# A change to a kernel

A Trainium2 kernel in raw Bass. Each change is traced through the code before it is run; then its result is given, and at the end why.

## The inputs

From the reference program:

~~~python
kernel_name = 'mk_vit_tower_cls_d2_tok_img1024_r4_108501'
~~~

The reference program's inputs, by name, type and shape:

~~~text
x: float32 [8, 1, 512, 256]
cls_tok: float32 [1, 1, 256]
L0_tok_w_qkv: float32 [768, 256]
L0_tok_b_qkv: float32 [768]
L0_tok_w_out: float32 [256, 256]
L0_tok_b_out: float32 [256]
L0_attn_W_alpha_w: float32 [256, 256]
L0_attn_W_alpha_b: float32 [256]
L0_attn_W_B_w: float32 [256, 256]
L0_attn_W_B_b: float32 [256]
L0_attn_W_C_w: float32 [256, 256]
L0_attn_W_C_b: float32 [256]
L0_attn_D_param: float32 [256]
L0_attn_ln_w: float32 [256]
L0_attn_ln_b: float32 [256]
L0_ffn_w1: float32 [1024, 256]
L0_ffn_conv_w: float32 [1024, 1, 3]
L0_ffn_conv_b: float32 [1024]
L0_ffn_w2: float32 [256, 1024]
L1_attn_W_in: float32 [1024, 256]
L1_attn_conv_w: float32 [512, 1, 4]
L1_attn_conv_b: float32 [512]
L1_attn_A_log: float32 [512, 16]
L1_attn_W_dt: float32 [512, 64]
L1_attn_b_dt: float32 [512]
L1_attn_W_B: float32 [16, 256]
L1_attn_W_C: float32 [16, 256]
L1_attn_W_out: float32 [256, 512]
L1_ffn_w_gate: float32 [1024, 256]
L1_ffn_w_up: float32 [1024, 256]
L1_ffn_w_down: float32 [256, 1024]
~~~

## The kernel

This version passes the check below. Parts that the changes do not touch are left out, as marked.

~~~python
from contextlib import ExitStack
import numpy as np
import concourse.bass as bass
from concourse import mybir
F32 = mybir.dt.float32
BF16 = mybir.dt.bfloat16
ALU = mybir.AluOpType
ACT = mybir.ActivationFunctionType
AX_X = mybir.AxisListType.X
RADD = bass.bass_isa.ReduceOp.add
B, S, D = 8, 512, 256
T = S + 1
P = 128
KT = D // P
H, HD = 16, 16
HG = 4
NG = H // HG
QT = S // P
HID = 1024
HT = HID // P
DI, NS, DTR = 512, 16, 64
DT = DI // P
PAIR = 2
# ... lines 24 to 29 left out
BANK = 512
ROWS_MAX = 6 * HD
KROWS = ROWS_MAX + 3
# ... lines 33 to 36 left out
for _name, _k in (("bq", 2), ("bk", 2), ("bo", 2), ("lnw", 2), ("lnb", 2), ("ba", 2), ("bB", 2), ("bC", 2),
                  ("Dp", 2), ("cls", 2), ("cw", 3 * HT), ("cb", HT), ("mw", 4 * DT), ("mb", DT), ("bdt", DT),
                  ("alog", DT * NS)):
# ... lines 40 to 46 stand in the diff
POOL_G = (0, 2, 3, 5, 6)
PE_CONV = (1, 2, 4, 7)
CONV_LAG = 3
# ... lines 50 to 52 left out
def tile_count(shared, p, c):
    mine = [k for k in range(HT) if (k in shared) == (c in shared)]
    return p * len(mine) + mine.index(c) + 1
Q_STEPS = (3, 3, 4, 5)
# ... lines 57 to 62 stand in the diff
        for p in range(PAIR):
            order.extend((n, p) for n in names)
    def ln(q):
# ... lines 66 to 80 left out
    for s in range(PAIR * HT + CONV_LAG):
        if s < PAIR * HT:
            order.append((f"f{s % HT}", s // HT))
        if s >= CONV_LAG and (s - CONV_LAG) % HT in PE_CONV:
            order.append((f"v{(s - CONV_LAG) % HT}c", (s - CONV_LAG) // HT))
# ... lines 86 to 95 stand in the diff
    ln(4)
    quantiser(2)
    each(*GU_ORDER)
# ... lines 99 to 101 left out
FILLS = {}
for _i, _f in enumerate(plan_fills()):
    if _f:
        FILLS[_f] = (_i % 4, sum(1 for _s, _ in FILLS.values() if _s == _i % 4))
# ... lines 106 to 112 left out
TAIL_DVE = 2
TAIL_ORDER = (2, 0, 3, 1)
def plan_units():
    u = []
    for s in range(STEPS):
        for t in range(QT):
            if s < HEADS:
                u.append(("S", s, t))
            if t == M_TILE and s % HG == 0 and 0 < s <= HEADS:
                u.append(("M", s // HG - 1))
        if s in (O_STEP, O_STEP + 1):
            u.append(("O", 0, s - O_STEP))
# ... lines 125 to 131 stand in the diff
        signals = []
        def signal(name):
            signals.append(ctx.enter_context(nc.semaphore(name)))
            return signals[-1]
        wq = sb("wq", [P, KT, D]); wk = sb("wk", [P, KT, D]); wv = sb("wv", [P, KT, D])
        bv = sb("bv", [P, D])
        wo = sb("wo", [P, NG, D])
        wa = sb("wa", [P, KT, D]); wB = sb("wB", [P, KT, D]); wC = sb("wC", [P, KT, D])
        w1 = sb("w1", [P, KT, HID], BF16); w2 = sb("w2", [P, HT, D], BF16)
# ... lines 141 to 153 stand in the diff
        ident = sb("ident", [P, P])
        mean_w = sb("mean_w", [P, P])
        eps = sb("eps", [P, 1]); eps_sq = sb("eps_sq", [P, 1])
        wsum = sb("wsum", [P, 8]); wtot = sb("wtot", [P, 8]); wscale = sb("wscale", [P, 8])
        winv = sb("winv", [P, 8])
        tok = sb("tok", [P, PAIR, 5, len(CHUNKS)])
        hres = sb("hres", [P, PAIR, KT, T])
        onorm = sb("onorm", [P, NG, S])
# ... lines 162 to 168 stand in the diff
        qkf = big[:, 0:PAIR * 4 * S].rearrange("p (b t q) -> p b t q", b=PAIR, t=4)
        mb = mid[:, 0:H * S].bitcast(BF16)
        q_stack = mb[:, 0:H * S].rearrange("p (h q) -> p h q", h=H)
# ... lines 172 to 177 left out
        W8 = HT * T + 8
# ... lines 179 to 186 left out
        def pad_columns(p):
            o = p * 2 * W8
# ... lines 189 to 202 stand in the diff
        def mid1(p, n):
            o = p * 4 * DT * T + n * T
            return mid[:, o:o + T]
        def mid4(p, n):
            o = p * 4 * DT * T + n * DT * T
            return mid[:, o:o + DT * T].rearrange("p (c t) -> p c t", c=DT)
# ... lines 209 to 213 left out
            return onorm[:, :, :].rearrange("p g q -> p (g q)")[:, o * P:(o + 1) * P]
        W4 = DT * S
# ... lines 216 to 227 stand in the diff
        def slot(name, p, rows=P):
            s, _ = FILLS[name, p]
            o = s * 2 * BANK + BANK - SPLIT
            return psum[0:rows, o:o + T]
# ... lines 232 to 241 left out
        def st_unit(v):
            o = (3 + 2 * (v % 2)) * BANK
# ... lines 244 to 253 stand in the diff
            ctx.enter_context(nc.semaphore(f"{n}_done")) for n in ("pe", "act", "dve", "pool"))
        weights_in = ctx.enter_context(nc.semaphore("weights_in"))
        raw_in = ctx.enter_context(nc.semaphore("raw_in"))
        setup_pool = ctx.enter_context(nc.semaphore("setup_pool"))
        setup_dve = ctx.enter_context(nc.semaphore("setup_dve"))
# ... lines 259 to 288 left out
        ln_normed = signal("ln_normed")
# ... lines 290 to 311 left out
        h_ready = signal("h_ready")
        m_tap0 = signal("m_tap0")
# ... lines 314 to 336 stand in the diff
        y_tail = signal("y_tail")
        scanned = signal("scanned")
        hc_ready = signal("hc_ready")
# ... lines 340 to 355 left out
        def col(name, k=0):
            return vec[:, VEC[name] + k:VEC[name] + k + 1]
        def q_of(q, p):
            return q * PAIR + p + 1
# ... lines 360 to 367 left out
        readers = {}
        for p in range(PAIR):
# ... lines 370 to 386 left out
            for c in range(HT):
                if c in PE_CONV:
                    readers[f"v{c}c", p] = (f_silu, HT * p + c + 1)
                readers[f"f{c}", p] = (f_copied if c in POOL_F else f_dve, tile_count(POOL_F, p, c))
                readers[f"G{c}", p] = (g_copied if c in POOL_G else g_dve, tile_count(POOL_G, p, c))
# ... lines 392 to 400 stand in the diff
            eng.wait_ge(full[s], n + 1)
        block = ctx.enter_context(nc.Block())
        @block.sync
        def _(sp):
            def load_x(turn):
                for p in range(PAIR):
                    sp.dma_start(xin[:, p], x[turn * PAIR + p].rearrange("k p q -> p k q")).then_inc(x_in[p], 16)
# ... lines 408 to 419 left out
            def turn(i, last):
                def stack_tile(t):
                    def rows(dst, slots, k, part):
# ... lines 423 to 453 left out
                for g in range(NGRP):
                    stack_max(g)
                    if 1 <= g <= NG:
                        if g == 1:
                            sp.wait_ge(parts_stored, 16)
# ... lines 459 to 464 stand in the diff
                for p in range(PAIR):
                    sp.wait_ge(h_ready, 2 * PAIR + 2 * p + 2)
                    sp.dma_start(out[i * PAIR + p].rearrange("k p t -> p k t"), hres[:, p]).then_inc(stored, 16)
                for done in (pe_done, act_done, dve_done, pool_done):
                    sp.wait_ge(done, i + 1)
                if not last:
                    sp.nop(nofuse=True)
                    sp.sem_clear(signal_range)
# ... lines 473 to 478 left out
        def _(pe):
# ... lines 480 to 482 left out
            with pe.Fori(0, TURNS) as i:
                pe.wait_ge(turn_start, i + 1)
                pe.nop(nofuse=True)
                def slot_free(name, p):
                    s, n = FILLS[name, p]
                    if n:
                        sig, k = readers[in_slot[s, n - 1]]
                        pe.wait_ge(sig, k)
                def fill(name, p, products, rows=P):
                    slot_free(name, p)
                    o = slot(name, p, rows)
                    for a, b in ((0, SPLIT), (SPLIT, T)):
                        for n, (lhs, rhs) in enumerate(products):
                            mm = nc.tensor.matmul(o[:, a:b], lhs, rhs[:, a:b], start=(n == 0),
                                                  stop=(n == len(products) - 1))
                    mm.then_inc(full[FILLS[name, p][0]], 1)
# ... lines 499 to 504 left out
                def convolve(p, c):
                    slot_free(f"v{c}c", p)
                    o, f = slot(f"v{c}c", p), padded(p, c)
                    for a, b in ((0, SPLIT), (SPLIT, T)):
                        for k in range(3):
                            mm = nc.tensor.matmul(o[:, a:b], tap(c, k), f[:, a + k:b + k], start=(k == 0), stop=(k == 2))
# ... lines 511 to 581 left out
                    nc.tensor.matmul(unit(("S", h, t)), q_stack[0:ROWS_MAX, h % H, t * P:(t + 1) * P],
                                                  k_stack[0:ROWS_MAX, h % H, :], start=True, stop=True).then_inc(
                                                      unit_full, 1)
# ... lines 585 to 665 left out
                for p in range(PAIR):
                    pe.wait_ge(q_ready, q_of(1, p))
                    for c in range(KT):
# ... lines 669 to 704 stand in the diff
                    if n == 0 and k:
                        pe.wait_ge(gated, k // NS)
                    for c in range(DT):
# ... lines 708 to 723 stand in the diff
                    fill(f"w{c}", p, [(wout[:, k, c * P:(c + 1) * P], mid4(p, 0)[:, k]) for k in range(DT)])
                project(0, 0)
                for n, c in enumerate(TAIL_ORDER):
                    if c < TAIL_DVE:
                        pe.wait_ge(tail_pool, c + 1)
                    else:
# ... lines 730 to 738 stand in the diff
                project(1, 1)
                layer_norm(4, lambda p: hres[:, p])
                token_maxima(2)
                token_rows(2)
                for p in range(PAIR):
                    pe.wait_ge(q_ready, q_of(2, p))
                    for name in GU_ORDER:
                        wt, c = (wg if name[0] == "G" else wu), int(name[1])
# ... lines 747 to 760 left out
        def _(act):
            def run(o, a, func, **kw):
                return nc.scalar.activation(o, a, func, **kw)
            def load_ln_exp():
                nc.scalar.preload_act_table_set("natural_log_exp_and_others")
# ... lines 766 to 769 left out
            with act.Fori(0, TURNS) as i:
# ... lines 771 to 805 left out
                for s in range(LAG_ST, STEPS + 2):
                    h = s - LAG_ST
                    r, k = divmod(s - LAG_PV - HG + 1, HG)
                    for u in range(2):
                        v = 2 * h + u
                        if h < HEADS:
# ... lines 812 to 816 left out
                            run(probs[:, h // HG % 2, h % HG, 2 * u:2 * u + 2], st_unit(v), ACT.Exp,
                                               scale=HD ** -0.5).then_inc(probs_ready, 1)
# ... lines 819 to 832 left out
                for p in range(PAIR):
                    act.wait_ge(ln_normed, q_of(0, p))
                    for c in range(KT):
                        run(mid2(p, 1)[:, c], mid2(p, 1)[:, c], ACT.Identity, bias=col("lnb", c),
                                      scale=col("lnw", c)).then_inc(affine, 1)
# ... lines 838 to 850 left out
                for s in range(PAIR * HT + 5):
# ... lines 852 to 856 left out
                    if 0 <= p < PAIR and c not in PE_CONV:
                        act.wait_ge(f_pool if c in POOL_F else f_dve, tile_count(POOL_F, p, c))
                        run(big8(p, 1)[:, c], big8(p, 0)[:, c], ACT.Identity, bias=col("cb", c),
                                     scale=col("cw", 3 * c + 1)).then_inc(f_mid, 1)
                    p, c = divmod(s - 5, HT)
                    if 0 <= p < PAIR and c in PE_CONV:
                        wait_full(act, f"v{c}c", p)
                        run(big8(p, 1)[:, c], slot(f"v{c}c", p), ACT.Silu, bias=col("cb", c)).then_inc(f_silu, 1)
                    elif 0 <= p < PAIR:
                        act.wait_ge(f_tap2, tile_count(PE_CONV, p, c))
                        run(big8(p, 1)[:, c], big8(p, 1)[:, c], ACT.Silu).then_inc(f_silu, 1)
# ... lines 868 to 932 stand in the diff
                for s in range(PAIR * HT + 2):
                    p, c = divmod(s, HT)
                    if s < PAIR * HT and c in POOL_G:
                        wait_full(act, f"G{c}", p)
                        run(big8(p, 0)[:, c], slot(f"G{c}", p), ACT.Copy).then_inc(g_copied, 1)
# ... lines 938 to 946 left out
        def _(dve):
            V = nc.vector
            def affine2(o, a, s1, s2, op0, op1=ALU.bypass):
                return V.tensor_scalar(o, a, s1, s2, op0, op1)
            def over_channels(row, tiles=KT):
                return row.unsqueeze(1).broadcast_to([P, tiles, T])
            V.memset(eps[:, :], EPS).then_inc(setup_dve, 1)
            V.memset(eps_sq[:, :], EPS * EPS).then_inc(setup_dve, 1)
            V.memset(mean_w[:, :], 1.0 / D).then_inc(setup_dve, 1)
            V.memset(wsum[:, :], 0.0).then_inc(setup_dve, 1)
# ... lines 957 to 963 stand in the diff
            dve.wait_ge(setup_dve, done)
            for n, raw in enumerate(raws):
                V.tensor_reduce(wsum[:, n:n + 1], raw, AX_X, ALU.add, apply_absolute_value=True).then_inc(setup_dve, 1)
                done += 1
            dve.wait_ge(setup_pool, SETUP_POOL + 1)
            affine2(wscale[:, :], wtot[:, :], 1.0 / (HID * D), 1e-5, ALU.mult, ALU.max).then_inc(setup_dve, 1)
            done += 1
            dve.wait_ge(setup_dve, done)
# ... lines 972 to 990 left out
            with dve.Fori(0, TURNS) as i:
# ... lines 992 to 1092 left out
                    V.tensor_reduce(negmax[:, h // HG % 2, k:k + 1], unit(("S", h, t)), AX_X, ALU.max,
                                    negate=True).then_inc(unit_free, 1)
# ... lines 1095 to 1153 left out
                for s in range(PAIR * HT + 4):
# ... lines 1155 to 1160 left out
                    if 0 <= p < PAIR and c not in PE_CONV:
                        hd, acc = big8(p, 0)[:, c], big8(p, 1)[:, c]
# ... lines 1163 to 1166 left out
                    if 0 <= p < PAIR and c not in PE_CONV:
                        hd, acc = big8(p, 0)[:, c], big8(p, 1)[:, c]
# ... lines 1169 to 1179 left out
                scales(1, 1)
                round_tiles(1, 0)
                scale_tiles(1, 1)
# ... lines 1183 to 1245 stand in the diff
                for p in range(PAIR):
                    V.tensor_tensor(bxc0[:, p], first[:, p, 0:NS], first[:, p, NS:2 * NS], ALU.mult).then_inc(
                        first_state, 1)
# ... lines 1249 to 1254 stand in the diff
                    V.tensor_tensor(b0[:, p], x0.unsqueeze(1).broadcast_to([P, NS, DT]),
                                    first[:, p, 0:NS].unsqueeze(2).broadcast_to([P, NS, DT]), ALU.mult).then_inc(
                                        first_state, 1)
                    V.scalar_tensor_tensor(out=mid4(p, 0)[:, :, 0], in0=x0, scalar=s0[:, p:p + 1],
                                           in1=mid4(p, 1)[:, :, 0], op0=ALU.mult, op1=ALU.mult).then_inc(first_state, 1)
# ... lines 1260 to 1312 left out
                dve.drain().then_inc(dve_done, 1)
        @block.gpsimd
# ... lines 1315 to 1328 stand in the diff
            with pool.Fori(0, TURNS) as i:
                pool.wait_ge(turn_start, i + 1)
                pool.nop(nofuse=True)
                G.memset(k_stack[ROWS_MAX:KROWS, :, :], 1.0).then_inc(pads, 1)
                pool.wait_ge(pads, 1)
                G.memset(vaug[:, :, :, :, HD:32].rearrange("p b k h e -> p (b k h) e"), 1.0).then_inc(pads, 1)
# ... lines 1335 to 1358 left out
                for p in range(PAIR):
                    pool.wait_ge(rows_copied, 2 * q_of(0, p))
                    for c in POOL_F:
                        pool.wait_ge(f_copied, tile_count(POOL_F, p, c))
                        G.tensor_tensor(big8(p, 0)[:, c], big8(p, 0)[:, c], mid1(p, 9), ALU.mult).then_inc(f_pool, 1)
                for p in range(PAIR):
                    pool.wait_ge(rows_copied, 2 * q_of(1, p) - 1)
                    G.tensor_tensor(
                        big8(p, 0)[:, DVE_TILES:], big8(p, 1)[:, DVE_TILES:],
                        mid1(p, 8).unsqueeze(1).broadcast_to([P, HT - DVE_TILES, T]), ALU.mult).then_inc(pool_scaled, 1)
                for p in range(PAIR):
# ... lines 1370 to 1387 stand in the diff
                spread_pool(0)
# ... lines 1389 to 1395 stand in the diff
                        hc_ready, 1)
# ... lines 1397 to 1403 stand in the diff
                    G.tensor_tensor(st(1, k)[:, c], st(0, k)[:, c], c_row(k), ALU.mult).then_inc(tail_pool, 1)
                for p in range(PAIR):
                    pool.wait_ge(rows_copied, 2 * q_of(2, p))
                    for c in POOL_G:
                        pool.wait_ge(g_copied, tile_count(POOL_G, p, c))
                        G.tensor_tensor(big8(p, 0)[:, c], big8(p, 0)[:, c], mid1(p, 9), ALU.mult).then_inc(g_pool, 1)
                for p in range(PAIR):
                    pool.wait_ge(rows_copied, 2 * q_of(3, p) - 1)
# ... lines 1412 to 1418 left out
def kernel(**inputs):
# ... lines 1420 to 1431 left out
    wB, wC = a["L1_attn_W_B"], a["L1_attn_W_C"]
# ... lines 1433 to 1445 left out
    ws = {
        "w1": a["L0_ffn_w1"].T, "w2": a["L0_ffn_w2"].T, "wg": a["L1_ffn_w_gate"].T, "wu": a["L1_ffn_w_up"].T,
        "wd": a["L1_ffn_w_down"].T,
        "wq": by_feature(qkv[:, 0]).T, "wk": by_feature(qkv[:, 1]).T, "wv": qkv[:, 2].reshape(D, D).T,
# ... lines 1450 to 1456 stand in the diff
    nc = _bacc.Bacc("TRN2", target_bir_lowering=False, num_devices=1)
    arrays = {"in_x": _np.ascontiguousarray(a["x"].reshape(B, S, KT, P).transpose(0, 2, 3, 1))}
    x = nc.dram_tensor("in_x", (B, KT, P, S), F32, kind="ExternalInput").ap()
    w = {}
    for name in _WEIGHTS:
# ... lines 1462 to 1469 stand in the diff
~~~

## The check

Each version is built for the chip and then run in the instruction-level simulator with its race detector on. The run must end, and the outputs must be finite and agree with the reference within bounds. A version can fail by a data race, a semaphore race, a deadlock, NaN or inf, wrong values, a read of memory that it has not written, or a refusal by the build. The simulator fills memory that was never written with NaN and refuses most reads of bytes that still belong to an earlier tile. The race detector takes semaphore waits and drains, with what follows from them, as order. Queue order serves between TensorE's matmuls and transposes, except in the row-tile case below; on another engine it does not order a compute instruction's write after an earlier compute instruction's read, whatever the distance. It also counts as data races, when nothing orders them, two engines on one PSUM bank and 32-partition quadrant, reads included; two matmuls from different row tiles of one tiling mode into one bank and quadrant; and two Pool instructions in which different Q7 cores both read or both write the same 16 partitions, the cores being counted from each operand's start partition. A wait on an engine's compute instruction covers its earlier compute instructions. Most reads of SBUF or PSUM bytes last written under another tensor's name are refused, padding included.

## Change 1, to the kernel above

~~~diff
--- before.py
+++ after.py
@@ -40,7 +40,7 @@
     VEC[_name] = _n
     _n += _k
 NVEC = _n
-SETUP_POOL = 6
+SETUP_POOL = 2
 SETUP_DVE = 6 + 5 + 2 + 15 + 1
 DVE_TILES = 5
 POOL_F = (1, 2, 4, 5, 7)
@@ -57,6 +57,11 @@
 QK_ORDER = ("q0", "k0", "q1", "k1")
 QK_PLACE = (0, 2, 1, 3)
 GU_ORDER = ["G0", "G1"] + [n for c in range(HT - 2) for n in (f"G{c + 2}", f"U{c}")] + [f"U{HT - 2}", f"U{HT - 1}"]
+MAMBA_FILLS = [(f"d{c}", 0) for c in range(DT)] + [("x0", 0), ("x1", 0)] + [(f"d{c}", 1) for c in range(DT)] \
+    + [("x2", 0), ("x3", 0), ("bc", 0), ("bc", 1), ("x0", 1), ("x1", 1), ("z0", 0), ("z1", 0), ("x2", 1), ("x3", 1),
+       ("z2", 0), ("z3", 0)]
+Z_STEPS = (3, 6, 9, 12)
+ROWS = 4
 def plan_fills():
     order = []
     def each(*names):
@@ -86,10 +91,7 @@
     quantiser(1)
     each("g0", "g1")
     ln(3)
-    each(*[f"d{c}" for c in range(DT)])
-    each("bc")
-    each(*[f"x{c}" for c in range(DT)])
-    each(*[f"z{c}" for c in range(DT)])
+    order.extend(MAMBA_FILLS)
     while len(order) % 4 != 2:
         order.append(None)
     each("w0", "w1")
@@ -125,7 +127,7 @@
     u += [("O", 1, 0), ("O", 1, 1)]
     return u
 UNITS = {k: i for i, k in enumerate(plan_units())}
-def build(nc, x, w, scratch, out):
+def build(nc, x, w, scratch, bc_dram, out):
     with ExitStack() as ctx:
         def sb(name, shape, dt=F32):
             return ctx.enter_context(nc.sbuf_tensor(name, shape, dt))
@@ -141,13 +143,12 @@
         wg = sb("wg", [P, KT, HID], BF16); wu = sb("wu", [P, KT, HID], BF16); wd = sb("wd", [P, HT, D], BF16)
         wx = sb("wx", [P, KT, DI]); wz = sb("wz", [P, KT, DI])
         wdt = sb("wdt", [P, DI])
-        wbc = sb("wbc", [P, KT, 96])
+        wbc = sb("wbc", [P, KT, 2 * NS])
         wout = sb("wout", [P, DT, D])
         vec = sb("vec", [P, NVEC])
         aneg = sb("aneg", [P, DT * NS])
-        sel = sb("sel", [96, 32], BF16)
-        ones96 = sb("ones96", [96, P], BF16)
-        bc0 = sb("bc0", [96, PAIR, 32], BF16)
+        ones32 = sb("ones32", [2 * NS, P])
+        bc0 = sb("bc0", [2 * NS, PAIR, 2 * NS])
         first = sb("first", [P, PAIR, 32])
         b0 = sb("b0", [P, PAIR, NS, DT])
         bxc0 = sb("bxc0", [P, PAIR, NS]); s0 = sb("s0", [P, PAIR])
@@ -162,7 +163,6 @@
         osb = sb("osb", [P, S]); lsum = sb("lsum", [P, S])
         negmax = sb("negmax", [P, 2, HG * QT])
         nm_rows = sb("nm_rows", [HG * QT, 3, P], BF16)
-        bcp = sb("bcp", [96, PAIR, T + 1], BF16)
         big = sb("big", [P, 2 * (2 * HT * T + 16)])
         mid = sb("mid", [P, PAIR * 4 * DT * T])
         probs = big[:, 0:2 * HG * QT * S].rearrange("p (b j k q) -> p b j k q", b=2, j=HG, k=QT)
@@ -189,14 +189,16 @@
             return big[:, o:o + HT * (T + 1)].rearrange("p (c t) -> p c t", c=HT)[:, :, 0:1], \
                 big[:, o + HT * (T + 1):o + HT * (T + 1) + 1]
         def big_un(p):
-            o = p * 2 * W8
+            o = (0, 2 * W8 + DT * T)[p]
             return big[:, o:o + KT * T].rearrange("p (c t) -> p c t", c=KT)
         def big_sq(p):
-            o = p * 2 * W8 + KT * T
+            o = (KT * T, 2 * W8 + 2 * DT * T + KT * T)[p]
             return big[:, o:o + KT * T].rearrange("p (c t) -> p c t", c=KT)
         def big4(p, n):
-            o = p * 2 * W8 + 2 * KT * T + n * DT * T
+            o = (2 * KT * T + n * DT * T, 2 * W8 + n * (DT * T + KT * T))[p]
             return big[:, o:o + DT * T].rearrange("p (c t) -> p c t", c=DT)
+        def bc_rows(p):
+            return big_sq(p)[0:2 * NS, 0]
         def mid2(p, n):
             o = p * 4 * DT * T + n * KT * T
             return mid[:, o:o + KT * T].rearrange("p (c t) -> p c t", c=KT)
@@ -216,12 +218,13 @@
         def st(n, i):
             o = (0, 3)[n] * W4 + i % (3, 2)[n] * W4
             return big[:, o:o + W4].rearrange("p (c t) -> p c t", c=DT)
-        def c_row(i):
-            o = 5 * W4 + (i % 2) * S
+        def row(n):
+            o = big.shape[1] - 10 * S + n * S
             return big[:, o:o + S]
-        def b_row(i):
-            o = 5 * W4 + 2 * S + (i % 2) * S
-            return big[:, o:o + S]
+        def b_row(k):
+            return row((6, 7, 0, 1)[k % ROWS])
+        def c_row(k):
+            return row((8, 9, 2, 3)[k % ROWS])
         def b_dve(k):
             return DT - 1 - k % 2
         psum = ctx.enter_context(nc.psum_tensor("psum", [P, 8 * BANK], F32))
@@ -244,10 +247,9 @@
             return psum[:, o:o + 2 * BANK].rearrange("p (k q) -> p k q", k=2)
         pv_bank = psum[:, 7 * BANK:8 * BANK]
         y_psum = psum[:, 0:4 * BANK].rearrange("p (c t) -> p c t", c=DT)
-        c_psum = psum[:, 6 * BANK:7 * BANK]
-        b_psum = psum[:, 7 * BANK:8 * BANK]
+        z_psum = psum[:, 7 * BANK:8 * BANK]
         def a_psum(j):
-            o = (4 + j % 2) * BANK
+            o = (4 + j % 3) * BANK
             return psum[:, o:o + BANK]
         turn_start = ctx.enter_context(nc.semaphore("turn_start"))
         pe_done, act_done, dve_done, pool_done = (
@@ -314,23 +316,26 @@
         m_tap = signal("m_tap")
         m_silu = signal("m_silu")
         z_silu = signal("z_silu")
-        bc_split = signal("bc_split")
+        z_first = signal("z_first")
+        z_full = signal("z_full")
+        z_raw = signal("z_raw")
+        z_late = signal("z_late")
+        bc_copied = signal("bc_copied")
+        bc_stored = [signal(f"bc_stored{p}") for p in range(PAIR)]
+        b_in = [signal(f"b_in{n}") for n in range(ROWS)]
+        c_in = [signal(f"c_in{n}") for n in range(ROWS)]
         sp_pre = signal("sp_pre")
         sp_act = signal("sp_act")
         sp_round = signal("sp_round")
         sp_sum = signal("sp_sum")
         dt_ready = signal("dt_ready")
         dtx_ready = signal("dtx_ready")
-        b_spread = signal("b_spread")
-        c_spread = signal("c_spread")
         bc_first = signal("bc_first")
         first_full = signal("first_full")
         first_copied = signal("first_copied")
         first_state = signal("first_state")
         decay = signal("decay")
-        c_copied = signal("c_copied")
         b_used = signal("b_used")
-        b_copied = signal("b_copied")
         b_pool = signal("b_pool")
         tail_pool = signal("tail_pool")
         tail_dve = signal("tail_dve")
@@ -392,9 +397,9 @@
                 readers[f"U{c}", p] = (prod, HT * p + c + 1)
             for c in range(DT):
                 readers[f"x{c}", p] = (m_tap, 3 * (DT * p + c) + 3)
-                readers[f"z{c}", p] = (z_silu, DT * p + c + 1)
+                readers[f"z{c}", p] = (z_silu, c + 1)
                 readers[f"d{c}", p] = (sp_pre, DT * p + c + 1)
-            readers["bc", p] = (bc_split, 6 * p + 2)
+            readers["bc", p] = (bc_copied, p + 1)
         in_slot = {place: key for key, place in FILLS.items()}
         def wait_full(eng, name, p):
             s, n = FILLS[name, p]
@@ -459,6 +464,24 @@
                         sp.wait_ge(st_full, 2 * HG * g)
                         stack_quarter(g - 1, q_stack, Q_PARTS, 0)
                         stack_quarter(g - 1, k_stack, K_PARTS, 2)
+                for p in range(PAIR):
+                    sp.wait_ge(bc_copied, p + 1)
+                    sp.dma_start(bc_dram[p], bc_rows(p)).then_inc(bc_stored[p], 16)
+                for k in range(PAIR * NS):
+                    p, n = divmod(k, NS)
+                    if k == 0:
+                        sp.wait_ge(bc_stored[0], 16)
+                    if k == 2:
+                        sp.wait_ge(bc_stored[1], 16)
+                        sp.wait_ge(dt_ready, PAIR)
+                    if k >= ROWS:
+                        sp.wait_ge(b_used, k - ROWS + 1)
+                        sp.wait_ge(b_pool, k - ROWS + 1)
+                    sp.dma_start(b_row(k), bc_dram[p, n:n + 1, 1:T].broadcast_to([P, S])).then_inc(b_in[k % ROWS], 16)
+                    if k >= ROWS:
+                        sp.wait_ge(hc_ready, k - ROWS + 1)
+                    sp.dma_start(c_row(k), bc_dram[p, NS + n:NS + n + 1, 1:T].broadcast_to([P, S])).then_inc(
+                        c_in[k % ROWS], 16)
                 if not last:
                     sp.wait_ge(q_ready, 4 * PAIR)
                     load_x(i + 1)
@@ -669,36 +692,39 @@
                         fill(f"g{c}", p, [(w2[:, k, c * P:(c + 1) * P], mid_bf(p, 5, HT)[:, k]) for k in range(HT)])
                 layer_norm(3, lambda p: hres[:, p])
                 warm("d0", 0, WARM["LN3"])
-                for p in range(PAIR):
-                    pe.wait_ge(ln_normed, q_of(3, p))
-                    for c in range(DT):
-                        fill(f"d{c}", p, [(wdt[:, c * P:(c + 1) * P], big_un(p)[:, 0])])
-                for p in range(PAIR):
-                    fill("bc", p, [(wbc[:, k], big_un(p)[:, k]) for k in range(KT)], rows=96)
-                for p in range(PAIR):
-                    for c in range(DT):
-                        fill(f"x{c}", p, [(wx[:, k, c * P:(c + 1) * P], big_un(p)[:, k]) for k in range(KT)])
-                for p in range(PAIR):
-                    for c in range(DT):
-                        fill(f"z{c}", p, [(wz[:, k, c * P:(c + 1) * P], big_un(p)[:, k]) for k in range(KT)])
-                pe.wait_ge(z_silu, DT * PAIR)
-                pe.wait_ge(bc_split, 6 * PAIR)
-                pe.wait_ge(bc_first, 1)
-                nc.tensor.matmul(c_psum[:, 0:PAIR * 32], ones96[:, :], bc0[:, :, :].rearrange("p b r -> p (b r)"),
+                def mamba_input(name, p):
+                    kind, c = name[0], int(name[-1]) if name != "bc" else 0
+                    if kind == "d":
+                        fill(name, p, [(wdt[:, c * P:(c + 1) * P], big_un(p)[:, 0])])
+                    elif kind == "b":
+                        fill(name, p, [(wbc[:, k], big_un(p)[:, k]) for k in range(KT)], rows=2 * NS)
+                    else:
+                        wt = wx if kind == "x" else wz
+                        fill(name, p, [(wt[:, k, c * P:(c + 1) * P], big_un(p)[:, k]) for k in range(KT)])
+                for name, p in MAMBA_FILLS:
+                    if name == "d0":
+                        pe.wait_ge(ln_normed, q_of(3, p))
+                    mamba_input(name, p)
+                sig, n = readers[in_slot[3, FILLS["w1", 0][1] - 1]]
+                pe.wait_ge(sig, n)
+                for c in range(DT):
+                    for k in range(KT):
+                        nc.tensor.matmul(z_psum[:, 2 * PAIR * NS + c:2 * PAIR * NS + c + 1],
+                                         wz[:, k, c * P:(c + 1) * P], big_un(1)[:, k, 0:1],
+                                         start=(k == 0), stop=(k == KT - 1))
+                pe.wait_ge(bc_first, PAIR)
+                nc.tensor.matmul(z_psum[:, 0:2 * PAIR * NS], ones32[:, :], bc0[:, :, :].rearrange("p b r -> p (b r)"),
                                  start=True, stop=True).then_inc(first_full, 1)
-                def spread_row(k, r, o):
-                    return nc.tensor.matmul(o, sel[:, r:r + 1].broadcast_to([96, P]), bcp[:, k // NS, 1:T],
-                                            start=True, stop=True)
-                def spread_b(k):
-                    if k:
-                        pe.wait_ge(b_copied, k)
-                    spread_row(k, k % NS, b_psum).then_inc(b_spread, 1)
-                def spread_c(k):
-                    if k:
-                        pe.wait_ge(c_copied, k)
+                def late_z(c):
+                    if c:
+                        pe.wait_ge(z_raw, c)
                     else:
                         pe.wait_ge(first_copied, 1)
-                    spread_row(k, NS + k % NS, c_psum).then_inc(c_spread, 1)
+                        pe.wait_ge(z_first, 1)
+                    for k in range(KT):
+                        mm = nc.tensor.matmul(z_psum, wz[:, k, c * P:(c + 1) * P], big_un(1)[:, k, 1:T],
+                                              start=(k == 0), stop=(k == KT - 1))
+                    mm.then_inc(z_full, 1)
                 def add_y(k):
                     n = k % NS
                     pe.wait_ge(hc_ready, k + 1)
@@ -708,16 +734,11 @@
                         mm = nc.tensor.matmul(y_psum[:, c], ident[:, :], st(1, k)[:, c], start=(n == 0),
                                               stop=(n == NS - 1))
                     mm.then_inc(y_summed, 1)
-                spread_b(0)
-                spread_c(0)
-                spread_b(1)
                 for k in range(PAIR * NS):
-                    if k + 2 < PAIR * NS:
-                        spread_b(k + 2)
-                    if k + 1 < PAIR * NS:
-                        spread_c(k + 1)
                     if k:
                         add_y(k - 1)
+                    if k in Z_STEPS:
+                        late_z(Z_STEPS.index(k))
                 pe.wait_ge(gated, PAIR - 1)
                 pe.wait_ge(scanned, DT * NS * PAIR)
                 def project(p, c):
@@ -730,9 +751,7 @@
                         pe.wait_ge(tail_dve, c - TAIL_DVE + 1)
                     nc.tensor.matmul(y_psum[:, c], ident[:, :], st(1, PAIR * NS - 1)[:, c], start=False,
                                      stop=True).then_inc(y_tail, 1)
-                pe.wait_ge(c_copied, NS * PAIR)
-                pe.wait_ge(b_copied, NS * PAIR)
-                pe.wait_ge(tail_dve, DT - TAIL_DVE)
+                pe.wait_ge(z_raw, DT)
                 project(0, 1)
                 pe.wait_ge(gated, PAIR - 1 + DT)
                 project(1, 0)
@@ -868,65 +887,78 @@
                 copy_rows(1)
                 load_ln_exp()
                 layer_norm(3)
-                for p in range(PAIR):
-                    for c in range(DT):
-                        wait_full(act, f"d{c}", p)
-                        run(mid4(p, 2)[:, c], slot(f"d{c}", p), ACT.Identity, bias=col("bdt", c)).then_inc(sp_pre, 1)
+                def step_input(p, c):
+                    wait_full(act, f"d{c}", p)
+                    run(mid4(p, 2)[:, c], slot(f"d{c}", p), ACT.Identity, bias=col("bdt", c)).then_inc(sp_pre, 1)
+                def absolute(p):
                     act.wait_ge(sp_pre, DT * (p + 1))
                     run(mid4(p, 3), mid4(p, 2), ACT.Abs).then_inc(sp_act, 1)
+                def exponential(p):
+                    act.wait_ge(sp_act, 3 * p + 1)
+                    run(mid4(p, 3), mid4(p, 3), ACT.Exp, scale=-1.0).then_inc(sp_act, 1)
+                def logarithm(p):
+                    act.wait_ge(sp_act, 3 * p + 2)
+                    run(big4(p, 0), mid4(p, 3), ACT.Ln, bias=1.0).then_inc(sp_act, 1)
                 def first_tap(p, c):
                     wait_full(act, f"x{c}", p)
                     run(mid4(p, 0)[:, c], slot(f"x{c}", p), ACT.Identity, bias=col("mb", c),
                                   scale=col("mw", 4 * c + 3)).then_inc(m_tap0, 1)
-                for p in range(PAIR):
-                    act.wait_ge(sp_act, p + 1)
-                    run(mid4(p, 3), mid4(p, 3), ACT.Exp, scale=-1.0).then_inc(sp_act, 1)
-                for p in range(PAIR):
-                    first_tap(0, 2 * p)
-                    first_tap(0, 2 * p + 1)
-                    act.wait_ge(sp_act, PAIR + p + 1)
-                    run(big4(p, 0), mid4(p, 3), ACT.Ln, bias=1.0).then_inc(sp_act, 1)
+                def silu(p, c):
+                    act.wait_ge(m_tap, 3 * (DT * p + c) + 3)
+                    run(mid4(p, 0)[:, c], mid4(p, 0)[:, c], ACT.Silu).then_inc(m_silu, 1)
+                for c in range(DT):
+                    step_input(0, c)
+                absolute(0)
+                first_tap(0, 0)
+                first_tap(0, 1)
+                exponential(0)
+                for c in range(DT):
+                    step_input(1, c)
+                logarithm(0)
+                first_tap(0, 2)
+                absolute(1)
+                first_tap(0, 3)
+                exponential(1)
+                first_tap(1, 0)
+                logarithm(1)
                 nc.scalar.preload_act_table(ACT.Silu)
-                for c in range(DT):
-                    first_tap(1, c)
-                    act.wait_ge(m_tap, 3 * c + 3)
-                    run(mid4(0, 0)[:, c], mid4(0, 0)[:, c], ACT.Silu).then_inc(m_silu, 1)
-                for c in range(DT):
+                def silu_z(c):
                     wait_full(act, f"z{c}", 0)
                     run(mid4(0, 1)[:, c], slot(f"z{c}", 0), ACT.Silu).then_inc(z_silu, 1)
-                    act.wait_ge(m_tap, 3 * (DT + c) + 3)
-                    run(mid4(1, 0)[:, c], mid4(1, 0)[:, c], ACT.Silu).then_inc(m_silu, 1)
+                first_tap(1, 1)
+                silu(0, 0)
+                silu(0, 1)
+                silu_z(0)
+                silu_z(1)
+                first_tap(1, 2)
+                silu(0, 2)
+                silu(0, 3)
+                first_tap(1, 3)
+                silu_z(2)
+                silu_z(3)
                 for c in range(DT):
-                    wait_full(act, f"z{c}", 1)
-                    run(mid4(1, 1)[:, c], slot(f"z{c}", 1), ACT.Silu).then_inc(z_silu, 1)
-                load_ln_exp()
-                act.wait_ge(first_full, 1)
-                run(first[:, :, :].rearrange("p b r -> p (b r)"), c_psum[:, 0:PAIR * 32], ACT.Copy).then_inc(
+                    silu(1, c)
+                run(first[:, :, :].rearrange("p b r -> p (b r)"), z_psum[:, 0:2 * PAIR * NS], ACT.Copy).then_inc(
                     first_copied, 1)
                 act.wait_ge(dt_ready, PAIR)
-                act.wait_ge(bc_split, 6 * PAIR)
-                def copy_b(k):
-                    if k >= 2:
-                        act.wait_ge(b_pool, k - 1)
-                    act.wait_ge(b_used, k + 1)
-                    run(b_row(k), b_psum, ACT.Copy).then_inc(b_copied, 1)
-                copy_b(0)
                 for p in range(PAIR):
                     for n in range(NS):
                         k = NS * p + n
                         for c in range(DT):
                             j = DT * k + c
-                            if j >= 2:
-                                act.wait_ge(scanned, j - 1)
+                            if j >= 3:
+                                act.wait_ge(scanned, j - 2)
                             run(a_psum(j), mid4(p, 2)[:, c, 1:T], ACT.Exp,
                                          scale=aneg[:, c * NS + n:c * NS + n + 1]).then_inc(decay, 1)
-                            if c == 1:
-                                if k >= 2:
-                                    act.wait_ge(hc_ready, k - 1)
-                                act.wait_ge(c_spread, k + 1)
-                                run(c_row(k), c_psum, ACT.Copy).then_inc(c_copied, 1)
-                                if k + 1 < PAIR * NS:
-                                    copy_b(k + 1)
+                            if c == 2 and k in Z_STEPS:
+                                zc = Z_STEPS.index(k)
+                                act.wait_ge(z_full, zc + 1)
+                                run(mid4(1, 1)[:, zc, 1:T], z_psum, ACT.Copy).then_inc(z_raw, 1)
+                nc.scalar.preload_act_table(ACT.Silu)
+                act.wait_ge(z_raw, DT)
+                for c in TAIL_ORDER:
+                    run(mid4(1, 1)[:, c, 1:T], mid4(1, 1)[:, c, 1:T], ACT.Silu).then_inc(z_late, 1)
+                load_ln_exp()
                 layer_norm(4)
                 nc.scalar.preload_act_table(ACT.Silu)
                 copy_rows(2)
@@ -957,7 +989,7 @@
             V.memset(tok[:, :, :, :], 1.0).then_inc(setup_dve, 1)
             dve.wait_ge(setup_pool, 1)
             dve.wait_ge(setup_pool, SETUP_POOL)
-            V.memset(ones96[:, :], 1.0).then_inc(setup_dve, 1)
+            V.memset(ones32[:, :], 1.0).then_inc(setup_dve, 1)
             dve.wait_ge(raw_in, 16 * len(raw_w))
             raws = [big[:, n * raw_n:(n + 1) * raw_n] for n in range(len(raw_w))]
             done = 6
@@ -1183,63 +1215,66 @@
                 round_tiles(1, 1)
                 add_ffn(0, "g")
                 layer_norm(3, lambda p: hres[:, p])
-                for p in range(PAIR):
-                    ps, dst = slot("bc", p, 96), bcp[:, p, 0:T]
-                    r1, r2 = big_sq(p)[0:96, 0], big_sq(p)[0:96, 1]
+                def round_up(p):
+                    dve.wait_ge(sp_act, 3 * p + 2)
+                    affine2(big4(p, 1), mid4(p, 3), 1.0, 1.0, ALU.add, ALU.subtract).then_inc(sp_round, 1)
+                def taps(p, c):
+                    k = DT * p + c
+                    dve.wait_ge(m_tap0, k + 1)
+                    xp, acc = slot(f"x{c}", p), mid4(p, 0)[:, c]
+                    for n in range(1, 4):
+                        if n > 1:
+                            dve.wait_ge(m_tap, 3 * k + n - 1)
+                        V.scalar_tensor_tensor(out=acc[:, n:T], in0=xp[:, 0:T - n], scalar=col("mw", 4 * c + 3 - n),
+                                               in1=acc[:, n:T], op0=ALU.mult, op1=ALU.add).then_inc(m_tap, 1)
+                def copy_bc(p):
                     wait_full(dve, "bc", p)
-                    V.tensor_copy(dst, ps).then_inc(bc_split, 1)
-                    dve.wait_ge(bc_split, 6 * p + 1)
-                    V.tensor_tensor(r1, ps, dst, ALU.subtract).then_inc(bc_split, 1)
-                    dve.wait_ge(bc_split, 6 * p + 2)
-                    V.tensor_copy(dst[32:64], r1[32:64]).then_inc(bc_split, 1)
-                    V.tensor_copy(dst[64:96], r1[64:96]).then_inc(bc_split, 1)
-                    dve.wait_ge(bc_split, 6 * p + 4)
-                    V.tensor_tensor(r2[64:96], r1[64:96], dst[64:96], ALU.subtract).then_inc(bc_split, 1)
-                    dve.wait_ge(bc_split, 6 * p + 5)
-                    V.tensor_copy(dst[64:96], r2[64:96]).then_inc(bc_split, 1)
-                dve.wait_ge(bc_split, 6 * PAIR)
-                V.tensor_tensor(bc0[:, :, :], sel[:, :].unsqueeze(1).broadcast_to([96, PAIR, 32]),
-                                bcp[:, :, 0:1].broadcast_to([96, PAIR, 32]), ALU.mult).then_inc(bc_first, 1)
-                for p in range(PAIR):
-                    dve.wait_ge(sp_act, PAIR + p + 1)
-                    affine2(big4(p, 1), mid4(p, 3), 1.0, 1.0, ALU.add, ALU.subtract).then_inc(sp_round, 1)
-                for p in range(PAIR):
-                    for c in range(DT):
-                        k = DT * p + c
-                        dve.wait_ge(m_tap0, k + 1)
-                        xp, acc = slot(f"x{c}", p), mid4(p, 0)[:, c]
-                        for n in range(1, 4):
-                            if n > 1:
-                                dve.wait_ge(m_tap, 3 * k + n - 1)
-                            V.scalar_tensor_tensor(out=acc[:, n:T], in0=xp[:, 0:T - n], scalar=col("mw", 4 * c + 3 - n),
-                                                            in1=acc[:, n:T], op0=ALU.mult, op1=ALU.add).then_inc(
-                                                                m_tap, 1)
-                for p in range(PAIR):
+                    V.tensor_copy(bc_rows(p), slot("bc", p, 2 * NS)).then_inc(bc_copied, 1)
+                    dve.wait_ge(bc_copied, p + 1)
+                    affine2(bc0[:, p], ident[0:2 * NS, 0:2 * NS], bc_rows(p)[:, 0:1], None, ALU.mult).then_inc(bc_first, 1)
+                def steps_of(p):
                     flat = mid4(p, 2).rearrange("p c t -> p (c t)")
                     dve.wait_ge(sp_sum, 2 * p + 2)
                     V.scalar_tensor_tensor(out=flat, in0=flat, scalar=0.0,
                                                        in1=big4(p, 1).rearrange("p c t -> p (c t)"),
                                                        op0=ALU.max, op1=ALU.add).then_inc(dt_ready, 1)
+                taps(0, 0)
+                taps(0, 1)
+                round_up(0)
+                taps(0, 2)
+                taps(0, 3)
+                for p in range(PAIR):
+                    copy_bc(p)
+                round_up(1)
+                taps(1, 0)
+                taps(1, 1)
+                steps_of(0)
+                taps(1, 2)
+                taps(1, 3)
+                steps_of(1)
                 dve.wait_ge(dt_ready, PAIR)
+                dve.wait_ge(m_silu, DT * PAIR)
+                V.tensor_tensor(mid4(1, 3), mid4(1, 2), mid4(1, 0), ALU.mult).then_inc(dtx_ready, 1)
                 def spread(k):
-                    dve.wait_ge(b_spread, k + 1)
+                    dve.wait_ge(b_in[k % ROWS], 16 * (k // ROWS + 1))
                     if k >= 3:
                         dve.wait_ge(hc_ready, k - 2)
                     m = b_dve(k)
                     V.tensor_tensor(st(0, k)[:, 0:m], mid4(k // NS, 3)[:, 0:m, 1:T],
-                                    b_psum.unsqueeze(1).broadcast_to([P, m, S]), ALU.mult).then_inc(b_used, 1)
+                                    b_row(k).unsqueeze(1).broadcast_to([P, m, S]), ALU.mult).then_inc(b_used, 1)
                 def gate(p):
                     dve.wait_ge(y_summed, NS * (p + 1))
                     V.tensor_tensor(mid4(p, 0)[:, :, 1:T], y_psum, mid4(p, 1)[:, :, 1:T], ALU.mult).then_inc(gated, 1)
                 def finish_scan():
                     k = PAIR * NS - 1
-                    dve.wait_ge(c_copied, k + 1)
+                    dve.wait_ge(c_in[k % ROWS], 16 * (k // ROWS + 1))
                     dve.wait_ge(y_summed, k - 1)
                     for c in range(TAIL_DVE, DT):
                         dve.wait_ge(scanned, DT * k + c + 1)
-                        V.tensor_tensor(st(1, k)[:, c], st(0, k)[:, c], c_psum, ALU.mult).then_inc(tail_dve, 1)
+                        V.tensor_tensor(st(1, k)[:, c], st(0, k)[:, c], c_row(k), ALU.mult).then_inc(tail_dve, 1)
                     for n, c in enumerate(TAIL_ORDER):
                         dve.wait_ge(y_tail, n + 1)
+                        dve.wait_ge(z_late, n + 1)
                         V.tensor_tensor(mid4(PAIR - 1, 0)[:, c, 1:T], y_psum[:, c], mid4(PAIR - 1, 1)[:, c, 1:T],
                                         ALU.mult).then_inc(gated, 1)
                 dve.wait_ge(first_copied, 1)
@@ -1249,6 +1284,8 @@
                 dve.wait_ge(first_state, PAIR)
                 V.tensor_reduce(s0[:, :], bxc0[:, :, :], AX_X, ALU.add).then_inc(first_state, 1)
                 dve.wait_ge(dtx_ready, PAIR)
+                dve.wait_ge(z_silu, DT)
+                dve.wait_ge(z_first, 1)
                 dve.wait_ge(first_state, PAIR + 1)
                 for p in range(PAIR):
                     x0 = mid4(p, 3)[:, :, 0]
@@ -1315,14 +1352,9 @@
         def _(pool):
             G = nc.gpsimd
             G.memset(ident[:, :], 0.0).then_inc(setup_pool, 1)
-            G.memset(sel[:, :], 0.0).then_inc(setup_pool, 1)
-            pool.wait_ge(setup_pool, 2)
+            pool.wait_ge(setup_pool, 1)
             G.affine_select(out=ident[:, :], in_=ident[:, :], compare_op=ALU.not_equal, fill=1.0, base=0,
                             pattern=[[-1, P]], channel_multiplier=1).then_inc(setup_pool, 1)
-            for c in range(3):
-                pool.wait_ge(setup_pool, 3 + c)
-                G.affine_select(out=sel[:, :], in_=sel[:, :], compare_op=ALU.not_equal, fill=1.0, base=-32 * c,
-                                pattern=[[-1, 32]], channel_multiplier=1).then_inc(setup_pool, 1)
             pool.wait_ge(setup_dve, 11)
             G.partition_all_reduce(wtot[:, :], wsum[:, :], P, RADD).then_inc(setup_pool, 1)
             pool.wait_ge(setup_dve, SETUP_DVE)
@@ -1370,18 +1402,17 @@
                     e, u1 = mid4(p, 3), big4(p, 1)
                     pool.wait_ge(sp_round, p + 1)
                     G.tensor_tensor(u1, e, u1, ALU.subtract).then_inc(sp_sum, 1)
-                    pool.wait_ge(sp_act, 2 * PAIR + p + 1)
+                    pool.wait_ge(sp_act, 3 * p + 3)
                     pool.wait_ge(sp_sum, 2 * p + 1)
                     G.tensor_tensor(u1, big4(p, 0), u1, ALU.add).then_inc(sp_sum, 1)
-                for p in range(PAIR):
-                    pool.wait_ge(dt_ready, p + 1)
-                    pool.wait_ge(m_silu, DT * (p + 1))
-                    G.tensor_tensor(mid4(p, 3), mid4(p, 2), mid4(p, 0), ALU.mult).then_inc(dtx_ready, 1)
+                pool.wait_ge(dt_ready, 1)
+                pool.wait_ge(m_silu, DT)
+                G.tensor_tensor(mid4(0, 3), mid4(0, 2), mid4(0, 0), ALU.mult).then_inc(dtx_ready, 1)
                 def spread_pool(k):
                     m = b_dve(k)
                     if k >= 3:
                         pool.wait_ge(hc_ready, k - 2)
-                    pool.wait_ge(b_copied, k + 1)
+                    pool.wait_ge(b_in[k % ROWS], 16 * (k // ROWS + 1))
                     G.tensor_tensor(st(0, k)[:, m:DT], mid4(k // NS, 3)[:, m:DT, 1:T],
                                     b_row(k).unsqueeze(1).broadcast_to([P, DT - m, S]), ALU.mult).then_inc(b_pool, 1)
                 pool.wait_ge(dtx_ready, PAIR)
@@ -1389,7 +1420,7 @@
                 spread_pool(1)
                 for k in range(PAIR * NS - 1):
                     pool.wait_ge(scanned, DT * (k + 1))
-                    pool.wait_ge(c_copied, k + 1)
+                    pool.wait_ge(c_in[k % ROWS], 16 * (k // ROWS + 1))
                     if k >= 2:
                         pool.wait_ge(y_summed, k - 1)
                     G.tensor_tensor(st(1, k), st(0, k), c_row(k).unsqueeze(1).broadcast_to([P, DT, S]), ALU.mult).then_inc(
@@ -1397,7 +1428,7 @@
                     if k + 2 < PAIR * NS:
                         spread_pool(k + 2)
                 k = PAIR * NS - 1
-                pool.wait_ge(c_copied, k + 1)
+                pool.wait_ge(c_in[k % ROWS], 16 * (k // ROWS + 1))
                 pool.wait_ge(y_summed, k - 1)
                 for c in range(TAIL_DVE):
                     pool.wait_ge(scanned, DT * k + c + 1)
@@ -1450,7 +1481,7 @@
         "wo": wo.reshape(NG * P, D),
         "wa": a["L0_attn_W_alpha_w"].T, "wB": a["L0_attn_W_B_w"].T, "wC": a["L0_attn_W_C_w"].T,
         "wx": a["L1_attn_W_in"][:DI].T, "wz": a["L1_attn_W_in"][DI:].T,
-        "wbc": _np.concatenate([wB, wC] * 3).T, "wout": a["L1_attn_W_out"].T, "wdt": _np.concatenate([a["L1_attn_W_dt"].T, _np.zeros((P - DTR, DI), _np.float32)]),
+        "wbc": _np.concatenate([wB, wC]).T, "wout": a["L1_attn_W_out"].T, "wdt": _np.concatenate([a["L1_attn_W_dt"].T, _np.zeros((P - DTR, DI), _np.float32)]),
         "vec": _np.concatenate([cols[n] for n in VEC], axis=1),
         "bv": _np.broadcast_to(bqkv[:, 2].reshape(1, D), (P, D)),
     }
@@ -1462,8 +1493,9 @@
         arrays[f"in_{name}"] = _np.ascontiguousarray(ws[name])
         w[name] = nc.dram_tensor(f"in_{name}", ws[name].shape, F32, kind="ExternalInput").ap()
     scratch = nc.dram_tensor("scratch", (3, 4, P, S), BF16, kind="Internal").ap()
+    bc_dram = nc.dram_tensor("bc_rows", (PAIR, 2 * NS, T), F32, kind="Internal").ap()
     out = nc.dram_tensor("out_0", (B, KT, P, T), F32, kind="ExternalOutput").ap()
-    build(nc, x, w, scratch, out)
+    build(nc, x, w, scratch, bc_dram, out)
     r = _run(nc, [arrays], core_ids=[0])
     got = r.results[0]["out_0"]
     return _np.ascontiguousarray(got.transpose(0, 3, 1, 2).reshape(B, T, D))
~~~

### Trace

1. The diff in order.
   - `SETUP_POOL` goes 6 to 2. `MAMBA_FILLS`, `Z_STEPS` and `ROWS` are added, and `plan_fills` uses the new list (slots 0..3).
   - `wbc` shrinks to 32 columns. `sel`, `ones96` and `bcp` go, `ones32` comes, and `bc0` becomes F32.
   - `big_un`, `big_sq` and `big4` move for p=1. `bc_rows`, `row`, `b_row` and `c_row` are regions of `big`.
   - `z_psum` is bank 7, and `a_psum` cycles banks 4, 5, 6.
   - New signals are `z_first`, `z_full`, `z_raw`, `z_late`, `bc_copied`, `bc_stored`, `b_in`, `c_in`. The readers of z and bc change.
   - SP stores `bc_rows` to DRAM and loads broadcast rows.
   - PE gets a new fill order, column-0 z matmuls, the `first_full` matmul and `late_z`.
   - ACT is reordered, with `first` copied from `z_psum` and late z copied raw.
   - DVE gets a new order, `copy_bc`, and SBUF rows in `spread`. Pool loses the `sel` setup and waits on `b_in` and `c_in`. The host adds `bc_dram`.

2. Setup counts. Pool increments `setup_pool` at `G.memset(ident...)` and at the one remaining `affine_select`, giving 2. `partition_all_reduce` makes 3, which is `SETUP_POOL + 1`. DVE replaces one memset with one memset, so 11 and `SETUP_DVE` still fit.

3. Layout of `big`, in F32 columns. T=513 and W8=4112, so 2*W8=8224 and the total is 16432. For p=1, `big4(1,0)` is 8224..10276, `big_un(1)` 10276..11302, `big4(1,1)` 11302..13354 and `big_sq(1)` 13354..14380. `st` occupies 0..10240, so `big_un(1)` outlives the scan as `late_z` needs. The rows start at 16432-5120=11312.
   - k=0,1 use rows 6 to 9, from 14384 up, clear of `big_sq(1)`.
   - k=2 uses row 0, over `big4(1,1)`. SP first does `sp.wait_ge(bc_stored[1], 16)` and `sp.wait_ge(dt_ready, PAIR)`, and `steps_of(1)` is the last reader of `big4(1,1)`. Closed.

4. Does `st(0,0)` overwrite `bc_rows(0)` (columns 1026..1539) while the store still reads it? `spread(0)` waits for `b_in[0]` >= 16, and that DMA was issued after `sp.wait_ge(bc_stored[0], 16)`. Closed by that line.

5. Can one row's semaphore be met by another DMA? k=4 reuses `b_in[0]` only after `b_used` >= 1 and `b_pool` >= 1, and both consumers waited for 16 first. A middle trip, k=17, slot 1, is issued after `b_used` >= 14 and is awaited as 16*5=80. The last, k=31, slot 3, is awaited as 128. `c_row(k)` waits for `hc_ready` k-3 before overwriting. One DMA is in flight per semaphore, as the Trainium skill's page "DMA: Bandwidth & Descriptors" asks. Closed.

6. Softplus counts. ACT increments `sp_act` in the order abs0, exp0, ln0, abs1, exp1, ln1. DVE waits for 3p+2 (2, 5) after the exponential, and Pool for 3p+3 (3, 6) after the logarithm. `dtx_ready` gets one increment from Pool and one from DVE, and the scan's readers want `PAIR`. Both match.

7. Bank 7 start. PE waits for `readers[in_slot[3, FILLS["w1", 0][1] - 1]]` and writes `z_psum[:, 64:68]` as the column-0 z products. After `bc_first` >= 2 it writes `z_psum[:, 0:64]` with `.then_inc(first_full, 1)`. Who waits for `first_full`? The only printed wait was `act.wait_ge(first_full, 1)`, and the diff removes it. In the new ACT text the four `silu(1, c)` calls are followed at once by `run(first..., z_psum[:, 0:2 * PAIR * NS], ACT.Copy).then_inc(first_copied, 1)`.

8. Does another edge order that read? ACT's last waits before it are `wait_full(act, "z3", 0)` and `m_tap` up to 24.
   - The fill of z3 precedes the `z_psum` matmuls on PE, so its `full` count does not cover them. `m_tap` comes from DVE taps on x slots, also earlier fills.
   - PE's waits, on the slot-3 reader and on `bc_first`, point at DVE work or at ACT work no later than `z_silu` 4. None points at ACT's copy, which is later than those.
   
   So neither "write before read" nor "read before write" is ordered. ACT can read bank 7, all four quadrants, while PE writes it. The Trainium skill's page on PSUM (Partial Sum Buffer) gives a TensorE write and a ScalarE read of one bank and quadrant as a collision, and asks for a semaphore by bank. The missing edge exists on every schedule.

9. Is the omission perhaps filled by a left-out ACT line? The hunk header says 78 new lines, and the printed new side counts to 78, running from `copy_rows(1)` to `copy_rows(2)`. Nothing is hidden between `silu(1, c)` and the copy.

10. `z_first`. Waits are `pe.wait_ge(z_first, 1)` in `late_z(0)` and `dve.wait_ge(z_first, 1)` after `dtx_ready`. The name is new, so any increment must be an added line, and no added line has one. Columns 64..67 of `z_psum` are read by nobody, and `mid4(1, 1)[:, :, 0]` gets no z value. DVE therefore stops before the `b0` and `s0` state and never scans. ACT then issues decays for j=0,1,2 and stops at `act.wait_ge(scanned, 1)`. Pool stops at `scanned` >= 4 and PE at `hc_ready` >= 1. This is a certain hang in the first turn.

11. Which is reached sooner? The hang settles only after DVE passes `dve.wait_ge(first_copied, 1)`, whose increment comes from the unordered copy itself. Neither PE's matmul into `z_psum` nor ACT's copy depends on `z_first`, so both run, and the conflicting pair is complete before the run can stall for good.

12. Remaining places. `a_psum` j=2 uses bank 6, whose slot-3 users are fills ACT consumed itself or waited for through `m_tap`. The late z copy waits for `z_full` and the gate waits for `z_late` in `TAIL_ORDER`; both are consistent but unreachable. The removed `load_ln_exp()` leaves `ACT.Exp` after a Silu preload. Whether the builder adds a load there is not printed, and the verdict does not need it.

13. Weighing. Two certain faults come from the same gap in ACT's stream: the copy of `first` without a wait on `first_full`, and `z_first` never raised. The unordered access to bank 7 happens first, and the hang follows it. The forecast is a data race between PE's matmuls into `z_psum` and ACT's read. The hang is the alternative if the stop were reported ahead of the race.

Verdict before the run: it fails with a data race (chance of passing: 2 in 100).

### Result

The version failed with a data race.

~~~text
PsumBankConflict: PSUM bank conflict (core 0): PE WRITE(psum) and the earlier Activation READ(psum) both use PSUM bank 7, partitions 0-31, and nothing orders them: the earlier instruction is Activation instruction #212 and engine PE is only synchronized with Activation instructions through #205.
Prior Instruction I-3135 : ACT Activation out=[dt.float32@first_set:[[64, 128], [1, 64]]] in=[dt.float32@psum_set+3584:[[4096, 128], [1, 64]], 0, 1, 0] func=ActivationFunctionType.Copy  update:S[first_copied]++1
Current Instruction I-2050 :  PE Matmult wait:S[m_tap]>=24 out=[dt.float32@psum_set+3648:[[4096, 128], [1, 1]]] in=[dt.float32@big_set+10276:[[16448, 128], [1, 1]], dt.float32@wz_set:[[1024, 128], [1, 128]]] start_tensor_calc=True stop_tensor_calc=False tile_size=(128, 128) tile_position=(0, 0) 
~~~

## Trying a fix

Step 7 found it: Activation #212 is the `first` copy, reading byte 3584 with no wait on `first_full`; PE's column-0 z matmul writes byte 3648 behind `m_tap` 24, which reaches only #205. Step 10's missing `z_first` increment belongs at the same spot.

~~~diff
--- before.py
+++ after.py
@@ -939,4 +939,7 @@
                 for c in range(DT):
                     silu(1, c)
+                act.wait_ge(first_full, 1)
+                run(mid4(1, 1)[:, :, 0], z_psum[:, 2 * PAIR * NS:2 * PAIR * NS + DT], ACT.Silu).then_inc(z_first, 1)
+                load_ln_exp()
                 run(first[:, :, :].rearrange("p b r -> p (b r)"), z_psum[:, 0:2 * PAIR * NS], ACT.Copy).then_inc(
                     first_copied, 1)
~~~

`first_full` follows every column-0 product, so both ACT reads of bank 7 come after PE's writes, and `late_z(0)` already waits for both readers. The Silu fills `mid4(1, 1)[:, :, 0]` and raises `z_first` once, which frees PE and DVE. No cycle arises: `bc_first` needs only the earlier `copy_bc`. The last matmul's start clears bits of columns 64 to 67, not data. The scan has not run yet, so a hidden fault there is the main risk. Chance of passing: 84 in 100.

The patched version passed the check.

The run confirms that ordering and signalling together suffice in the simulator; no chip ran the patched version. It cures the fault, and ACT gives up only running ahead of PE's small products. `load_ln_exp()` was never tested alone, so its need is unproven. "reading byte 3584" and "writes byte 3648" are wrong: these are F32 elements, since bank 7 starts at element 7*512; its first byte is 14336.

## Why change 1 failed

The rule is stated by the check and by the Trainium skill's PSUM page: two engines need an order per bank and 32-partition quadrant, whichever columns they touch. Before the change `act.wait_ge(first_full, 1)` gave that order for the copy out of `c_psum`.

A chip would be harmed. The copy can run before the `first_full` matmul and take old bank contents into the initial state, an overlap can raise `PSUM_COLLISION`, and the missing `z_first` increment hangs the kernel anyway (not run).

The trace in hindsight. The forecast was right. Steps 7 and 8 decided it.

Step 3 is false at "the total is 16432" and "11312": 4*4112 = 16448, as the message's row stride shows, so the rows start at 11328 and rows 6 to 9 at 14400, not "14384". The conclusion survives, since `big_sq(1)` ends at 14380.

Step 10 is false in saying DVE stops "before the `b0` and `s0` state": the reduction into `s0` stands before `dve.wait_ge(z_first, 1)`; only `b0` and what follows it are blocked.

Step 8 left the semaphore of PE's slot-3 wait unresolved, which the message supplies. The `z_first` hang is real by the code, though no run reached it, and the patched version lacks it.

To carry over. When a change moves a PSUM result to a new bank and rewrites the reader's stream, check that some wait still orders the reader after the producer and that each new awaited semaphore has an increment; disjoint columns of one bank and quadrant do not excuse a missing order between two engines.
